# A change to a kernel

A Trainium2 kernel in raw Bass. Each change is traced through the code before it is run; then its result is given, and at the end why.

## The inputs

From the reference program:

~~~python
kernel_name = 'mk_macaron_d1_jaxref_r8_d8ef2b'
_drawn_inputs = setup_inputs
def setup_inputs(seed: int=0):
    np.random.seed(seed)
    _w = jnp.asarray
    def _L0_attn_setup():
        import jax, jax.numpy as jnp
        import numpy as np
        D_MODEL = 128
        N_HEADS = 16
        D_HEAD = D_MODEL // N_HEADS
        BATCH = 2
        SEQ = 256
        key = jax.random.key(seed)
        ks = jax.random.split(key, 5)
        s = 1.0 / np.sqrt(D_MODEL)
        return {'x': jax.random.normal(ks[0], (BATCH, SEQ, D_MODEL), dtype=jnp.float32), 'W_qkv': jax.random.normal(ks[1], (3 * D_MODEL, D_MODEL), dtype=jnp.float32) * s, 'b_qkv': jax.random.normal(ks[2], (3 * D_MODEL,), dtype=jnp.float32) * 0.01, 'W_out': jax.random.normal(ks[3], (D_MODEL, D_MODEL), dtype=jnp.float32) * s, 'b_out': jax.random.normal(ks[4], (D_MODEL,), dtype=jnp.float32) * 0.01}
    _L0_attn_in = _L0_attn_setup()
    def _L0_ffn_setup():
        import jax, jax.numpy as jnp
        import numpy as np
        B, S, D = (2, 256, 128)
        H, E, P, K = (8, 8, 128, 2)
        SCALE = 1.0 / np.sqrt(P)
        def _get_sel_gate(x, w, route_scale):
            logits = jnp.einsum('bsd,ed->bse', x, w).astype(jnp.float32)
            raw = logits.reshape(x.shape[0], x.shape[1], H, E)
            probs = jax.nn.sigmoid(raw)
            vals, idx = jax.lax.top_k(probs, K)
            vals = vals / jnp.clip(vals.sum(-1, keepdims=True), 1e-09)
            vals = vals * route_scale
            gate = (jax.nn.one_hot(idx, E, dtype=vals.dtype) * vals[..., None]).sum(-2)
            return gate
        key = jax.random.key(seed)
        ks = jax.random.split(key, 8)
        std = 1.0 / np.sqrt(D)
        return {'x': jax.random.normal(ks[0], (B, S, D), jnp.float32), 'q_w': jax.random.normal(ks[1], (H * P, D), jnp.float32) * std, 'k_w': jax.random.normal(ks[2], (H * P, D), jnp.float32) * std, 'v_w': jax.random.normal(ks[3], (H * E, D, P), jnp.float32) * std, 'o_w': jax.random.normal(ks[4], (H * E, P, D), jnp.float32) * (1.0 / np.sqrt(H * P)), 'sel_v_w': jax.random.normal(ks[5], (H * E, D), jnp.float32) * std, 'sel_o_w': jax.random.normal(ks[6], (H * E, D), jnp.float32) * std, 'route_scale': jnp.ones((1,), jnp.float32)}
    _L0_ffn_in = _L0_ffn_setup()
    _d = {'L0_attn_x': _L0_attn_in['x'], 'L0_attn_W_qkv': _L0_attn_in['W_qkv'], 'L0_attn_b_qkv': _L0_attn_in['b_qkv'], 'L0_attn_W_out': _L0_attn_in['W_out'], 'L0_attn_b_out': _L0_attn_in['b_out'], 'L0_ffn_q_w': _L0_ffn_in['q_w'], 'L0_ffn_k_w': _L0_ffn_in['k_w'], 'L0_ffn_v_w': _L0_ffn_in['v_w'], 'L0_ffn_o_w': _L0_ffn_in['o_w'], 'L0_ffn_sel_v_w': _L0_ffn_in['sel_v_w'], 'L0_ffn_sel_o_w': _L0_ffn_in['sel_o_w'], 'L0_ffn_route_scale': _L0_ffn_in['route_scale']}
    _x0 = _d['L0_attn_x']
    _d['L0_attn_x'] = jax.random.normal(jax.random.fold_in(jax.random.key(seed), 1), (4, 512, 128), dtype=_x0.dtype)
    del _x0
    return _d
def setup_inputs(seed=0):
    import zlib
    import numpy as np
    out = dict(_drawn_inputs(seed))
    spreads = {}
    factors = {'L0_attn_b_qkv': 5.929, 'L0_attn_b_out': 5.428}
    for name, (base, spread) in spreads.items():
        noise = np.random.default_rng([zlib.crc32(name.encode()), seed]).standard_normal(out[name].shape)
        drawn = base * np.exp(spread * noise) if base else spread * noise
        out[name] = jnp.asarray(drawn.astype(out[name].dtype))
    for name, factor in factors.items():
        out[name] = (out[name] * factor).astype(out[name].dtype)
    return out
~~~

## The kernel

This version passes the check below. Parts that the changes do not touch are left out, as marked.

~~~python
from contextlib import ExitStack
import numpy as np
import concourse.bass as bass
# ... lines 4 to 9 stand in the diff
B, S, D = 4, 512, 128
P = 128
QT = S // P
H, E = 8, 8
HE = H * E
G = 4
NH, DH = 16, 8
NG, GH = 4, 4
R = 32
LN_EPS = 1e-5
# ... lines 20 to 26 stand in the diff
    def then(self, ins):
        ins.then_inc(self.sem, 1)
        self.done += 1
        return ins
    def settle(self):
        self.eng.wait_ge(self.sem, self.base + self.done)
    def link(self, ins):
        self.then(ins)
        self.settle()
    def enter(self, i, per):
        self.before, self.per = self.done + 0, per
        self.base, self.done = i * per + self.before, 0
    def leave(self, trips):
        assert self.done == self.per, (self.done, self.per)
        self.base, self.done = 0, self.before + trips * self.per
def macaron_kernel(nc, x, W_qkv, b_qkv, W_out, b_out, q_w, k_w, v_w, o_w, sel_v_w, sel_o_w, route_scale, out):
    ctx = ExitStack()
    with ctx:
        def sb(name, shape, dt=F32, at=ctx):
            return at.enter_context(nc.sbuf_tensor(name, shape, dt))
        def sem(name):
            return ctx.enter_context(nc.semaphore(name))
# ... lines 49 to 52 left out
        ident = sb("ident", [P, P])
        selT = sb("selT", [D, 2 * HE])
        wqs = sb("wqs", [D, NG, P])
        wks = sb("wks", [D, NG, P])
        wvT = sb("wvT", [D, NH * DH])
        woT = sb("woT", [NH * DH, D])
        bvb = sb("bvb", [P, NH * DH])
        bout = sb("bout", [1, D])
        bst = sb("bst", [P, 2 * NG + 2])
        ones = sb("ones", [1, P])
        thr = sb("thr", [P, E])
        rsb = sb("rsb", [P, 2 * H])
# ... lines 65 to 72 stand in the diff
        tick = sb("tick", [P, 1])
        ptick = sb("ptick", [P, 1])
        ve = sb("ve", [P, QT])
        rstd = sb("rstd", [P, QT])
        xT = sb("xT", [D, S])
        xhl = sb("xhl", [D, 2, S], F32R)
        gate = sb("gate", [P, QT, 2 * HE])
        gn = sb("gn", [P, 2, QT, E])
# ... lines 81 to 83 left out
        base = ExitStack()
        with base:
            qhl = sb("qhl", [D, 2, S], F32R, base)
            chl = sb("chl", [P, 2, S], F32R, base)
            vv = sb("vv", [P, 2, QT, P], F32, base)
            pt = sb("pt", [P, QT, S], F32, base)
            pp = sb("pp", [P, 2, S], F32, base)
            vt = sb("vt", [P, 2, G * P], F32, base)
            ot = sb("ot", [P, 2, G * D], F32, base)
# ... lines 93 to 106 stand in the diff
            raw = sb("raw", [P, 4, E, P], F32, base)
            qraw = sb("qraw", [P, H, D], F32, base)
            kraw = sb("kraw", [P, H, D], F32, base)
            wraw = sb("wraw", [P, 3, D], F32, base)
            woraw = sb("woraw", [P, D], F32, base)
            selraw = sb("selraw", [P, D], F32, base)
            braw = sb("braw", [1, 3 * D], F32, base)
            rsraw = sb("rsraw", [1, 1], F32, base)
            brow = sb("brow", [1, 2 * NG + 2, P], F32, base)
            bvrow = sb("bvrow", [1, NH * DH], F32, base)
            mf = sb("mf", [P, H, D], F32, base)
        bank = [ctx.enter_context(nc.psum_tensor(f"bank{i}", [P, 512], F32)) for i in range(8)]
        gb = bank[0:4]
# ... lines 120 to 125 stand in the diff
        raw_free = sem("raw_free")
        ones_set = sem("ones_set")
        ident_set = sem("ident_set")
        pool_own = sem("pool_own")
# ... lines 130 to 142 left out
        xt_ready = sem("xt_ready")
        lg_mm = sem("lg_mm")
        lg_exp = sem("lg_exp")
# ... lines 146 to 157 left out
        c_lo = sem("c_lo")
# ... lines 159 to 166 left out
        o_dve = sem("o_dve")
        v_fold = sem("v_fold")
        o_acc = sem("o_acc")
        x_ffn = sem("x_ffn")
# ... lines 171 to 184 stand in the diff
        on_ready = sem("on_ready")
        ont_mm = sem("ont_mm")
        ont_ready = sem("ont_ready")
        proj_mm = sem("proj_mm")
        x_mha = sem("x_mha")
# ... lines 190 to 198 left out
        def _(sp):
# ... lines 200 to 209 left out
            for n in range(2 * H):
                if n >= 4:
                    sp.wait_ge(raw_free, n - 3)
                src = (wv_v, wo_v)[n % 2][:, (n // 2) * E:(n // 2 + 1) * E, :]
                sp.dma_start(raw[:, n % 4], src).then_inc(experts_in[n % 4], 16)
            sp.dma_start(xs[:, QT:, :], x_v[:, QT:, :]).then_inc(x_rest, 16)
            with sp.Fori(0, B) as b:
                sp.wait_ge(x_ffn, b + (B + 2))
                sp.dma_start(out_v[:, bass.ts(b, QT), :], xs[:, bass.ts(b, QT), :]).then_inc(stored, 16)
            sp.wait_ge(stored, 16 * B)
        @block.tensor
        def _(pe):
            mm, tr = nc.tensor.matmul, nc.tensor.transpose
            def split3(o, hi, lo, rhi, rlo):
# ... lines 224 to 239 stand in the diff
            tr(bank[0][:, 0:P], selraw[:], ident[:])
            tr(bank[0][:, P:2 * P], woraw[:], ident[:]).then_inc(tr_small, 1)
            for t in range(3):
                last = tr(bank[1][:, t * P:(t + 1) * P], wraw[:, t, :], ident[:])
            last.then_inc(tr_small, 1)
            for h in range(H):
                last = mm(bank[2 + h // 4][:, (h % 4) * P:(h % 4 + 1) * P], qraw[:, h, :], kraw[:, h, :],
                          start=True, stop=True)
            last.then_inc(mh_mm, 1)
            pe.wait_ge(ones_set, 1)
            pe.wait_ge(setup_rows, 1)
            for c in range(2 * NG + 2):
# ... lines 252 to 258 stand in the diff
                n = 4 * f + b
                t = 8 * f + b
                q, s_, u = 8 * n, UNITS * n, UNITS * n
                def query(h):
                    if h >= 2:
                        pe.wait_ge(c_lo, q + h - 1)
                    if h == 4:
                        pe.wait_ge(lg_exp, t + 2)
                    split3(qc[:], mh[:, 0, h, :], mh[:, 1, h, :], xhl[:, 0, :], xhl[:, 1, :]).then_inc(q_mm, 1)
                def score(h, k):
                    i = QT * h + k
                    if k == 0:
                        pe.wait_ge(q_lo, q + h + 1)
                    if i >= 2:
                        pe.wait_ge(s_exp, s_ + i - 1)
                    c = slice(k * P, (k + 1) * P)
                    split3(sbk[i % 2][:], qhl[:, 0, c], qhl[:, 1, c], xhl[:, 0, :], xhl[:, 1, :]).then_inc(s_mm, 1)
                def values(h, k, half):
                    i = QT * h + k
                    c = slice(k * P, (k + 1) * P)
                    done, free = ((v0_mm, v_act), (v1_mm, v_dve))[half]
                    if i >= 1:
                        pe.wait_ge(free, u + i)
                    e = slice(h * E + half * G, h * E + (half + 1) * G)
                    split3(gb[half][:], xhl[:, 0, c], xhl[:, 1, c], wv[:, 0, e, :], wv[:, 1, e, :]).then_inc(done, 1)
                def transposes(h, k):
                    i = QT * h + k
                    pe.wait_ge(s_exp, s_ + i + 1)
                    if i >= 1:
                        pe.wait_ge((pt_dve, pt_act)[(i - 1) % 2], 16 * n + (i - 1) // 2 + 1)
                    for c in range(QT):
                        last = tr(tb[:, c * P:(c + 1) * P], pp[:, i % 2, c * P:(c + 1) * P], ident[:])
                    last.then_inc(t_mm, 1)
                def context(h):
                    pe.wait_ge(pt_act, 16 * n + 2 * h + 2)
                    pe.wait_ge(pt_dve, 16 * n + 2 * h + 2)
                    pe.wait_ge(v_fold, u + QT * (h + 1))
                    if h < H - 1:
                        pe.wait_ge(q_lo, q + h + 2)
                    for c in range(QT):
                        last = mm(qc[:], vv[:, h % 2, c, :], pt[:, c, :], start=(c == 0), stop=(c == QT - 1))
                    last.then_inc(av_mm, 1)
                def outputs(h, k, half):
                    i = QT * h + k
                    c = slice(k * P, (k + 1) * P)
                    done, free = ((o0_mm, o_act), (o1_mm, o_dve))[half]
                    if k == 0 and half == 0:
                        pe.wait_ge(c_lo, q + h + 1)
                    if i == 0 and half == 0:
                        pe.wait_ge(x_ffn, n + 1)
                    if i >= 1:
                        pe.wait_ge(free, u + i)
# ... lines 311 to 313 left out
                if f == 1:
                    pe.wait_ge(x_mha, B + 1)
# ... lines 316 to 319 left out
                for h in range(H):
                    more, past = h < H - 1, h >= 1
                    for k in range(QT):
# ... lines 323 to 326 left out
                        score(h, k)
# ... lines 328 to 333 left out
                        if past and k == 0:
                            outputs(h - 1, k, 0)
                        if k == QT - 1:
                            transposes(h, k)
# ... lines 338 to 344 stand in the diff
                for k in range(QT):
                    outputs(H - 1, k, 0)
                    outputs(H - 1, k, 1)
            def mha_stage(b):
# ... lines 349 to 436 stand in the diff
            with pe.Fori(0, B) as b:
                ffn_stage(0, b)
            with pe.Fori(0, B) as b:
                mha_stage(b)
            with pe.Fori(0, B) as b:
                ffn_stage(1, b)
# ... lines 443 to 454 stand in the diff
                                  scale=-FFN_SCALE)
            last.then_inc(mh_scaled, 1)
            prep(0)
            prep_exp(0)
            for n in range(2 * H):
# ... lines 460 to 462 left out
                activation(w[:, 0, h * E:(h + 1) * E, :], raw[:, n % 4], ACT.Copy).then_inc(act_setup, 1)
            def ffn_stage(f, b):
# ... lines 465 to 467 left out
                def query(h):
                    act.wait_ge(q_mm, q + h + 1)
                    activation(qhl[:, 0, :], qc[:], ACT.Copy).then_inc(q_hi, 1)
                def context(h):
                    act.wait_ge(av_mm, q + h + 1)
                    activation(chl[:, 0, :], qc[:], ACT.Copy).then_inc(c_hi, 1)
                def values(h, k):
# ... lines 475 to 478 left out
                    for e in range(G):
                        last = activation(vt[:, i % 2, e * P:(e + 1) * P], gb[0][:, e * P:(e + 1) * P], ACT.Copy,
                                          scale=gate[:, k, h * E + e:h * E + e + 1])
                    last.then_inc(v_act, 1)
                def softmax(h, k):
                    i = QT * h + k
                    act.wait_ge(s_min, u + i + 1)
                    if i >= 2:
                        act.wait_ge(t_mm, u + i - 1)
                    activation(pp[:, i % 2, :], sbk[i % 2][:], ACT.Exp, bias=nmin[:, h % 2, k:k + 1], scale=-1.0,
                               accum_out=den[:, h % 2, k:k + 1]).then_inc(s_exp, 1)
                def copy_pt(h, k):
                    i = QT * h + k
                    act.wait_ge(t_mm, u + i + 1)
                    if k == 1 and h >= 1:
                        act.wait_ge(av_mm, q + h)
                    activation(pt[:, :, k * P:(k + 1) * P], tb[:].rearrange("p (c q) -> p c q", c=QT),
                               ACT.Copy).then_inc(pt_act, 1)
                def outputs(h, k):
# ... lines 498 to 504 left out
                    for e in range(G):
                        last = activation(o[:, e * D:(e + 1) * D], gb[2][:, e * D:(e + 1) * D], ACT.Copy,
                                          scale=gn[:, h % 2, k, e:e + 1])
                    last.then_inc(o_act, 1)
                act.wait_ge(prep_done, t + 1)
                if f == 1:
                    act.wait_ge(x_mha, B + 1)
# ... lines 512 to 514 left out
                for h in range(H):
                    more, past = h < H - 1, h >= 1
                    for k in range(QT):
# ... lines 518 to 526 left out
                        if k == 2:
                            copy_pt(h, 1)
                        if (h, k) == (3, 0):
                            prep(t + 1)
                        if (h, k) == (3, 2):
                            prep_exp(t + 1)
                    copy_pt(h, QT - 1)
                    context(h)
                for k in range(QT):
                    outputs(H - 1, k)
            def mha_stage(b):
# ... lines 538 to 562 stand in the diff
                        act.wait_ge(ott_mm, NG * b + g)
                    activation(oT[:], tb[:], ACT.Copy).then_inc(ot_ready, 1)
# ... lines 565 to 586 stand in the diff
                mha_stage(b)
            with act.Fori(0, B) as b:
                ffn_stage(1, b)
        @block.vector
        def _(dve):
            v = nc.vector
# ... lines 593 to 599 stand in the diff
                for k in range(QT):
                    last = v.bn_stats(st[:, k, :], xs[:, nb * QT + k, :])
                own.link(last)
                v.memset(tick[:], 0.0)
                for k in range(QT):
                    last = v.bn_aggr(mv[:, k, :], st[:, k, :])
                last.then_inc(mv_ready, 1)
            def normalise(n, nb):
                dve.wait_ge(rstd_ready, n + 1)
                for k in range(QT):
                    last = v.tensor_scalar(xn[:, k, :], xs[:, nb * QT + k, :], mv[:, k, 0:1], rstd[:, k:k + 1],
                                           ALU.subtract, ALU.mult)
                last.then_inc(xn_ready, 1)
            def sigmoids(n):
                dve.wait_ge(lg_exp, n + 1)
# ... lines 615 to 632 left out
            def gates(n):
                sigmoids(n)
                ranks(*range(1, E))
                weights()
            def commit(free):
# ... lines 638 to 640 left out
                v.tensor_tensor(xhl[:, 1, :], xT[:], xhl[:, 0, :].bitcast(F32), ALU.subtract).then_inc(prep_done, 1)
# ... lines 642 to 644 left out
            v.memset(wqs[:], 0.0)
            v.memset(wks[:], 0.0)
            for e in range(E):
                v.memset(thr[:, e:e + 1], float(e - (E - 3)))
            own.link(v.memset(brow[:], 0.0))
            v.tensor_copy(ones[:], ones[:]).then_inc(ones_set, 1)
            v.memset(gsum[:], 0.0).then_inc(x_mha, 1)
            dve.wait_ge(x_first, 16)
            statistics(0)
            normalise(0, 0)
            dve.wait_ge(small_in, SMALL)
            heads = braw[:].rearrange("p (h c) -> p h c", h=NH)
# ... lines 657 to 665 stand in the diff
            dve.wait_ge(tr_small, 2)
            v.tensor_copy(selT[:], bank[0][:, 0:P]).then_inc(sel_ready, 1)
            v.tensor_copy(woT[:], bank[0][:, P:2 * P])
# ... lines 669 to 675 stand in the diff
            v.tensor_copy(bst[:], bank[4][:, 0:2 * NG + 2])
            v.tensor_copy(bvb[:], bank[5][:, 0:NH * DH])
            v.tensor_copy(rsb[:, 0:H], bank[5][:, P:P + 1].to_broadcast([P, H]))
            own.link(v.tensor_scalar_mul(rsb[:, H:2 * H], bank[5][:, P:P + 1].to_broadcast([P, H]), 0.5))
            dve.wait_ge(mh_scaled, 1)
            own.link(v.tensor_copy(mh[:, 0, :, :], mf[:]))
            v.tensor_tensor(mh[:, 1, :, :], mf[:], mh[:, 0, :, :].bitcast(F32), ALU.subtract)
            gates(0)
            for n in range(2 * H):
# ... lines 685 to 687 left out
                v.tensor_tensor(w[:, 1, h * E:(h + 1) * E, :], raw[:, n % 4],
                                w[:, 0, h * E:(h + 1) * E, :].bitcast(F32), ALU.subtract).then_inc(raw_free, 1)
            commit(lambda: None)
            dve.wait_ge(x_rest, 16)
            def ffn_stage(f, b):
# ... lines 693 to 696 left out
                def query(h):
                    dve.wait_ge(q_hi, q + h + 1)
                    v.tensor_tensor(qhl[:, 1, :], qc[:], qhl[:, 0, :].bitcast(F32), ALU.subtract).then_inc(q_lo, 1)
                def context(h):
                    dve.wait_ge(c_hi, q + h + 1)
                    v.tensor_tensor(chl[:, 1, :], qc[:], chl[:, 0, :].bitcast(F32), ALU.subtract).then_inc(c_lo, 1)
                def row_max(h, k):
                    i = QT * h + k
                    dve.wait_ge(s_mm, u + i + 1)
                    v.tensor_reduce(nmin[:, h % 2, k:k + 1], sbk[i % 2][:], AX.X, ALU.min).then_inc(s_min, 1)
                def values(h, k):
# ... lines 708 to 710 left out
                    for e in range(G):
                        o = vt[:, i % 2, e * P:(e + 1) * P]
                        last = v.scalar_tensor_tensor(o, gb[1][:, e * P:(e + 1) * P],
                                                      gate[:, k, h * E + G + e:h * E + G + e + 1], o, ALU.mult, ALU.add)
                    last.then_inc(v_dve, 1)
                def outputs(h, k):
# ... lines 717 to 722 left out
                    for e in range(G):
                        o = row[:, e * D:(e + 1) * D]
                        last = v.scalar_tensor_tensor(o, gb[3][:, e * D:(e + 1) * D],
                                                      gn[:, h % 2, k, G + e:G + e + 1], o, ALU.mult, ALU.add)
                    last.then_inc(o_dve, 1)
                def copy_pt(h, k):
                    i = QT * h + k
                    dve.wait_ge(t_mm, u + i + 1)
                    if k == 0 and h >= 1:
                        dve.wait_ge(av_mm, q + h)
                    v.tensor_copy(pt[:, :, k * P:(k + 1) * P], tb[:].rearrange("p (c q) -> p c q", c=QT))\
                        .then_inc(pt_dve, 1)
# ... lines 735 to 740 left out
                if f == 1:
                    dve.wait_ge(x_mha, B + 1)
# ... lines 743 to 745 left out
                for h in range(H):
# ... lines 747 to 757 left out
                    if h == 1:
                        dve.wait_ge(x_ffn, n + 1)
# ... lines 760 to 769 left out
                    context(h)
                commit(lambda: dve.wait_ge(gn_ready, q + H))
                for k in range(QT):
                    outputs(H - 1, k)
            def mha_stage(b):
                t = B + b
                m = MU * b
# ... lines 777 to 837 stand in the diff
            own.leave(B)
            with dve.Fori(0, B) as b:
                own.enter(b, FFN_OWN)
                ffn_stage(1, b)
            own.leave(B)
        @block.gpsimd
        def _(pool):
            g_ = nc.gpsimd
            own = Chain(pool, pool_own)
            PREP = 1
            def rstd_(n):
                pool.wait_ge(mv_ready, n + 1)
                own.link(g_.tensor_tensor(ve[:], mv[:, :, 1], eps[:], ALU.add))
                g_.tensor_tensor(rstd[:], ve[:], ph[:], ALU.pow).then_inc(rstd_ready, 1)
# ... lines 852 to 854 left out
            g_.memset(ptick[:], 0.0).then_inc(x_ffn, 1)
            pool.wait_ge(ones_set, 1)
            rstd_(0)
            def ffn_stage(f, b):
# ... lines 859 to 861 left out
                def fold_values(h, k):
# ... lines 863 to 868 left out
                    g_.tensor_tensor(vv[:, h % 2, k, :], a[:, 0:P], a[:, P:2 * P], ALU.add).then_inc(v_fold, 1)
                def add_outputs(h, k):
                    i = QT * h + k
                    pool.wait_ge(o_dve, u + i + 1)
                    g_.tensor_tensor(acc[:, k, :], acc[:, k, :], ot[:, i % 2, :], ALU.add).then_inc(o_acc, 1)
                for k in range(QT):
                    fold_values(0, k)
                for h in range(H):
# ... lines 877 to 881 left out
                    if h == 1:
                        rstd_(t + 1)
                for k in range(QT):
                    add_outputs(H - 1, k)
                pool.wait_ge(o_acc, (UNITS - QT) * (n + 1))
                own.link(g_.tensor_tensor(acc[:, :, 0:2 * D], acc[:, :, 0:2 * D], acc[:, :, 2 * D:4 * D], ALU.add))
                own.link(g_.tensor_tensor(acc[:, :, 0:D], acc[:, :, 0:D], acc[:, :, D:2 * D], ALU.add))
                xb = xs[:, bass.ts(b, QT), :]
                g_.tensor_tensor(xb, xb, acc[:, :, 0:D], ALU.add).then_inc(x_ffn, 1)
            FFN_OWN = UNITS + PREP + 2
            with pool.Fori(0, B) as b:
# ... lines 893 to 901 stand in the diff
                ffn_stage(1, b)
            own.leave(B)
_INS = ["L0_attn_x", "L0_attn_W_qkv", "L0_attn_b_qkv", "L0_attn_W_out", "L0_attn_b_out", "L0_ffn_q_w", "L0_ffn_k_w",
        "L0_ffn_v_w", "L0_ffn_o_w", "L0_ffn_sel_v_w", "L0_ffn_sel_o_w", "L0_ffn_route_scale"]
# ... lines 906 to 918 left out
~~~

## The check

Each version is built for the chip and then run in the instruction-level simulator with its race detector on. The run must end, and the outputs must be finite and agree with the reference within bounds. A version can fail by a data race, a semaphore race, a deadlock, NaN or inf, wrong values, a read of memory that it has not written, or a refusal by the build. The simulator fills memory that was never written with NaN and refuses most reads of bytes that still belong to an earlier tile.

## Change 1, to the kernel above

~~~diff
--- before.py
+++ after.py
@@ -4,6 +4,7 @@
 from concourse import mybir
 F32 = mybir.dt.float32
 F32R = mybir.dt.float32r
+BF16 = mybir.dt.bfloat16
 ALU = mybir.AluOpType
 ACT = mybir.ActivationFunctionType
 AX = mybir.AxisListType
@@ -20,7 +21,11 @@
 FFN_SCALE = 1.0 / float(np.sqrt(P))
 MHA_SCALE = 1.0 / float(np.sqrt(DH))
 UNITS = H * QT
-MU = NG * QT * GH
+GU = QT * GH
+MU = NG * GU
+RING = 3
+LAG = 24
+STEPS = MU + LAG
 class Chain:
     def __init__(self, eng, sem):
         self.eng, self.sem, self.done, self.base = eng, sem, 0, 0
@@ -65,8 +70,8 @@
         ph = sb("ph", [P, QT])
         eps = sb("eps", [P, QT])
         xn = sb("xn", [P, QT, D])
-        cnt = sb("cnt", [P, QT * 2 * H, E])
-        cmp_ = sb("cmp", [P, QT * 2 * H, E])
+        cnt = sb("cnt", [P, QT * 2 * H, E], BF16)
+        cmp_ = sb("cmp", [P, QT * 2 * H, E], BF16)
         gsum = sb("gsum", [P, QT * 2 * H])
         st = sb("st", [P, QT, 6])
         mv = sb("mv", [P, QT, 2])
@@ -93,14 +98,13 @@
             acc = sb("acc", [P, QT, G * D], F32, base)
         base = ExitStack()
         with base:
-            qk = sb("qk", [P, 2, 2, S], F32R, base)
+            qk = sb("qk", [P, RING, 2, S], F32R, base)
             vext = sb("vext", [P, QT, NH, R], F32, base)
-            pm = sb("pm", [P, GH, S], F32, base)
-            ptm = sb("ptm", [P, GH, QT, P], F32, base)
-            qkf = sb("qkf", [P, 2, S], F32, base)
+            pm = sb("pm", [P, 2 * GH, S], F32, base)
+            mmax = sb("mmax", [P, 2, QT, GH], F32, base)
+            mrow = sb("mrow", [P, QT, GH, R], F32R, base)
             oT = sb("oT", [P, S], F32, base)
             oN = sb("oN", [P, QT, NH, DH], F32, base)
-            mmax = sb("mmax", [P, GH], F32, base)
             mrd = sb("mrd", [P, QT, GH], F32, base)
         base = ExitStack()
         with base:
@@ -120,6 +124,7 @@
         sbk = bank[4:6]
         tb = bank[6]
         qc = bank[7]
+        kc = bank[5]
         x_first = sem("x_first")
         x_rest = sem("x_rest")
         small_in = sem("small_in")
@@ -171,14 +176,17 @@
         mv_mm = sem("mv_mm")
         vext_ready = sem("vext_ready")
         qk_mm = sem("qk_mm")
-        qkf_ready = sem("qkf_ready")
+        qk_hi = sem("qk_hi")
+        qk_masked = sem("qk_masked")
         qk_ready = sem("qk_ready")
         ms_mm = sem("ms_mm")
         m_max = sem("m_max")
+        m_split = sem("m_split")
+        m_tr = sem("m_tr")
+        m_added = sem("m_added")
+        mrow_set = sem("mrow_set")
+        mb_mm = sem("mb_mm")
         m_exp = sem("m_exp")
-        mt_mm = sem("mt_mm")
-        mpt_act = sem("mpt_act")
-        mpt_dve = sem("mpt_dve")
         mav_mm = sem("mav_mm")
         ot_ready = sem("ot_ready")
         ott_mm = sem("ott_mm")
@@ -224,16 +232,15 @@
                 mm(o, hi, rhi, start=True, stop=False)
                 mm(o, hi, rlo, start=False, stop=False)
                 return mm(o, lo, rhi, start=False, stop=True)
-            def prep_transpose(n, free):
+            def prep_transpose(n, at=qc):
                 pe.wait_ge(xn_ready, n + 1)
-                free()
-                for k in range(QT):
-                    last = tr(qc[:, k * P:(k + 1) * P], xn[:, k, :], ident[:])
+                for k in range(QT):
+                    last = tr(at[:, k * P:(k + 1) * P], xn[:, k, :], ident[:])
                 last.then_inc(xt_mm, 1)
-            def prep_logits(n):
+            def prep_logits(n, at=qc):
                 pe.wait_ge(xt_ready, n + 1)
                 for k in range(QT):
-                    last = mm(qc[:, k * P:(k + 1) * P], xT[:, k * P:(k + 1) * P], selT[:], start=True, stop=True)
+                    last = mm(at[:, k * P:(k + 1) * P], xT[:, k * P:(k + 1) * P], selT[:], start=True, stop=True)
                 last.then_inc(lg_mm, 1)
             pe.wait_ge(small_in, SMALL)
             pe.wait_ge(ident_set, 1)
@@ -252,7 +259,7 @@
                 mm(bank[4][:, c:c + 1], brow[0:1, c, :], ones[0:1, 0:1], start=True, stop=True)
             mm(bank[5][:, 0:NH * DH], ones[0:1, :], bvrow[0:1, :], start=True, stop=True)
             mm(bank[5][:, P:P + 1], ones[0:1, :], rsraw[0:1, :], start=True, stop=True).then_inc(rows_mm, 1)
-            prep_transpose(0, lambda: None)
+            prep_transpose(0)
             pe.wait_ge(sel_ready, 1)
             prep_logits(0)
             def ffn_stage(f, b):
@@ -338,7 +345,8 @@
                         if past:
                             outputs(h - 1, k, 1)
                         if (h, k) == (3, 0):
-                            prep_transpose(t + 1, lambda: pe.wait_ge(c_lo, q + 3))
+                            pe.wait_ge(c_lo, q + 3)
+                            prep_transpose(t + 1)
                         if (h, k) == (3, 1):
                             prep_logits(t + 1)
                     context(h)
@@ -349,88 +357,97 @@
                 t = B + b
                 m = MU * b
                 def stack(g):
-                    for c, w in enumerate((wqs, wks)):
-                        n = 2 * g + c
-                        if n >= 1:
-                            pe.wait_ge(qkf_ready, 2 * NG * b + n)
-                        mm(qc[:], w[:, g, :], xT[:], start=True, stop=True).then_inc(qk_mm, 1)
+                    if g >= 1:
+                        pe.wait_ge(qk_ready, 2 * NG * b + 2 * g)
+                    mm(qc[:], wqs[:, g, :], xT[:], start=True, stop=True).then_inc(qk_mm, 1)
+                    mm(kc[:], wks[:, g, :], xT[:], start=True, stop=True).then_inc(qk_mm, 1)
                 def score(i):
-                    g, k, j = i // (QT * GH), i // GH % QT, i % GH
-                    if i % (QT * GH) == 0:
+                    g, k, j = i // GU, i // GH % QT, i % GH
+                    if i % GU == 0:
                         pe.wait_ge(qk_ready, 2 * NG * b + 2 * g + 2)
-                    if i >= GH:
-                        pe.wait_ge(m_exp, m + i - GH + 1)
+                    if i >= 3:
+                        pe.wait_ge(m_max, m + i - 2)
                     r = slice(R * j, R * j + R)
-                    mm(bank[j][:], qk[r, g % 2, 0, k * P:(k + 1) * P], qk[r, g % 2, 1, :],
+                    mm(bank[i % 3][:], qk[r, g % RING, 0, k * P:(k + 1) * P], qk[r, g % RING, 1, :],
                        start=True, stop=True).then_inc(ms_mm, 1)
-                def transposes(i):
-                    pe.wait_ge(m_exp, m + i + 1)
+                def maxima(g):
+                    pe.wait_ge(m_split, NG * b + g + 1)
+                    for k in range(QT):
+                        last = tr(kc[:, k * P:(k + 1) * P],
+                                  mrow[:, k, :, :].rearrange("p j r -> p (j r)").bitcast(F32), ident[:])
+                    last.then_inc(m_tr, 1)
+                def score_t(i):
+                    g, c, j = i // GU, i // GH % QT, i % GH
+                    if i % GU == 0:
+                        pe.wait_ge(m_added, NG * b + g + 1)
                     if i >= 2:
-                        pe.wait_ge((mpt_act, mpt_dve)[i % 2], MU // 2 * b + i // 2)
-                    for c in range(QT):
-                        last = tr(sbk[i % 2][:, c * P:(c + 1) * P], pm[:, i % GH, c * P:(c + 1) * P], ident[:])
-                    last.then_inc(mt_mm, 1)
-                def context(g, k):
-                    a = QT * g + k
-                    pe.wait_ge(mpt_act, MU // 2 * b + GH // 2 * (a + 1))
-                    pe.wait_ge(mpt_dve, MU // 2 * b + GH // 2 * (a + 1))
-                    if k == 0 and g == 0:
+                        pe.wait_ge(m_exp, m + i - 1)
+                    r = slice(R * j, R * j + R)
+                    mm(bank[3 + i % 2][:], qk[r, g % RING, 1, c * P:(c + 1) * P], qk[r, g % RING, 0, :],
+                       start=True, stop=True).then_inc(mb_mm, 1)
+                def context(a):
+                    g, c = a // QT, a % QT
+                    pe.wait_ge(m_exp, m + GH * (a + 1))
+                    if c == 0 and g == 0:
                         pe.wait_ge(vext_ready, b + 1)
-                    if k == 0 and g >= 1:
+                    if c == 0 and g >= 1:
                         pe.wait_ge(ot_ready, NG * b + g)
-                    for c in range(QT):
-                        for j in range(GH):
-                            last = mm(tb[R * j:R * j + R, k * P:(k + 1) * P], vext[:, c, GH * g + j, :],
-                                      ptm[:, j, c, :], start=(c == 0), stop=(c == QT - 1), skip_group_check=True)
+                    for j in range(GH):
+                        last = mm(tb[R * j:R * j + R, :], vext[:, c, GH * g + j, :], pm[:, (GH * a + j) % (2 * GH), :],
+                                  start=(c == 0), stop=(c == QT - 1), skip_group_check=True)
                     last.then_inc(mav_mm, 1)
                 def out_transposes(g):
                     pe.wait_ge(ot_ready, NG * b + g + 1)
-                    if g < NG - 1:
-                        pe.wait_ge(qkf_ready, 2 * NG * b + 2 * min(g + 2, NG))
+                    if g >= 1:
+                        pe.wait_ge(on_ready, NG * b + g)
                     for k in range(QT):
                         last = tr(qc[:, k * P:(k + 1) * P], oT[:, k * P:(k + 1) * P], ident[:])
                     last.then_inc(ott_mm, 1)
-                pe.wait_ge(xt_ready, t + 1)
-                pe.wait_ge(lg_exp, t + 1)
                 pe.wait_ge(prep_done, t + 1)
                 pe.wait_ge(x_ffn, B + 1)
                 pe.wait_ge(x_mha, b + 1)
                 for k in range(QT):
-                    last = mm(qc[:, k * P:(k + 1) * P], xT[:, k * P:(k + 1) * P], wvT[:], start=True, stop=True)
+                    last = mm(bank[3][:, k * P:(k + 1) * P], xT[:, k * P:(k + 1) * P], wvT[:], start=True, stop=True)
                 last.then_inc(mv_mm, 1)
-                pe.wait_ge(vext_ready, b + 1)
                 stack(0)
-                LEAD = 3
-                for i in range(LEAD):
-                    score(i)
-                for i in range(MU):
-                    g, u = i // (QT * GH), i % (QT * GH)
-                    if i + LEAD < MU:
-                        score(i + LEAD)
-                    transposes(i)
-                    if i % GH == 0 and i >= GH:
-                        a = i // GH - 1
-                        context(a // QT, a % QT)
-                    if g >= 1 and u == 3:
-                        out_transposes(g - 1)
-                    if g < NG - 1 and u == 6:
+                for s in range(STEPS):
+                    g, w = s // GU, s % GU
+                    i = s - LAG
+                    if s < MU:
+                        score(s)
+                    if i == 0:
+                        pe.wait_ge(vext_ready, b + 1)
+                    if i >= 0:
+                        score_t(i)
+                    if i >= GH and i % GH == 2:
+                        context(i // GH - 1)
+                    if g < NG - 1 and w == 10:
                         if g >= 1:
-                            pe.wait_ge(on_ready, NG * b + g)
+                            pe.wait_ge(m_added, NG * b + g)
                         stack(g + 1)
-                    if g == NG - 1 and u == 6:
-                        prep_transpose(t + 1, lambda: pe.wait_ge(on_ready, NG * b + NG - 1))
-                    if g == NG - 1 and u == 9:
-                        prep_logits(t + 1)
-                context(NG - 1, QT - 1)
-                pe.wait_ge(lg_exp, t + 2)
+                    if 1 <= g <= NG and w == 3:
+                        if g < NG:
+                            pe.wait_ge(qk_ready, 2 * NG * b + 2 * g + 2)
+                        else:
+                            pe.wait_ge(lg_exp, t + 2)
+                        maxima(g - 1)
+                    if g >= 2 and w == 14:
+                        pe.wait_ge(qk_ready, 2 * NG * b + 2 * min(g + 2, NG))
+                        out_transposes(g - 2)
+                    if s == 55:
+                        pe.wait_ge(m_added, NG * b + 3)
+                        prep_transpose(t + 1, kc)
+                    if s == 59:
+                        prep_logits(t + 1, kc)
+                context(NG * QT - 1)
                 out_transposes(NG - 1)
                 pe.wait_ge(on_ready, NG * b + NG)
                 for k in range(QT):
-                    last = tr(sbk[0][:, k * P:(k + 1) * P], oN[:, k, :, :].rearrange("p h d -> p (h d)"), ident[:])
+                    last = tr(bank[0][:, k * P:(k + 1) * P], oN[:, k, :, :].rearrange("p h d -> p (h d)"), ident[:])
                 last.then_inc(ont_mm, 1)
                 pe.wait_ge(ont_ready, b + 1)
                 for k in range(QT):
-                    o = sbk[1][:, k * P:(k + 1) * P]
+                    o = bank[1][:, k * P:(k + 1) * P]
                     mm(o, oT[:, k * P:(k + 1) * P], woT[:], start=True, stop=False)
                     last = mm(o, ones[0:1, :], bout[0:1, :], start=False, stop=True)
                 last.then_inc(proj_mm, 1)
@@ -443,12 +460,12 @@
         @block.scalar
         def _(act):
             activation = nc.scalar.activation
-            def prep(n):
+            def prep(n, at=qc):
                 act.wait_ge(xt_mm, n + 1)
-                activation(xT[:], qc[:], ACT.Copy).then_inc(xt_ready, 1)
-            def prep_exp(n):
+                activation(xT[:], at[:], ACT.Copy).then_inc(xt_ready, 1)
+            def prep_exp(n, at=qc):
                 act.wait_ge(lg_mm, n + 1)
-                activation(xn[:].rearrange("p t d -> p (t d)"), qc[:], ACT.Exp, scale=-1.0).then_inc(lg_exp, 1)
+                activation(xn[:].rearrange("p t d -> p (t d)"), at[:], ACT.Exp, scale=-1.0).then_inc(lg_exp, 1)
             act.wait_ge(mh_mm, 1)
             for h in range(2):
                 last = activation(mf[:, 4 * h:4 * h + 4, :].rearrange("p h d -> p (h d)"), bank[2 + h][:], ACT.Copy,
@@ -538,25 +555,17 @@
                 t = B + b
                 m = MU * b
                 def stack(g):
+                    if g >= RING:
+                        act.wait_ge(mb_mm, m + GU * (g - RING + 1))
                     for c in range(2):
-                        n = 2 * g + c
-                        act.wait_ge(qk_mm, 2 * NG * b + n + 1)
-                        if n >= 2:
-                            act.wait_ge(qk_ready, 2 * NG * b + n - 1)
-                        activation(qkf[:, c, :], qc[:], ACT.Identity,
-                                   bias=bst[:, c * NG + g:c * NG + g + 1]).then_inc(qkf_ready, 1)
+                        act.wait_ge(qk_mm, 2 * NG * b + 2 * g + c + 1)
+                        activation(qk[:, g % RING, c, :], (qc, kc)[c][:], ACT.Identity,
+                                   bias=bst[:, c * NG + g:c * NG + g + 1]).then_inc(qk_hi, 1)
                 def softmax(i):
-                    act.wait_ge(m_max, m + i + 1)
-                    if i >= GH:
-                        act.wait_ge(mt_mm, m + i - GH + 1)
-                    activation(pm[:, i % GH, :], bank[i % GH][:], ACT.Exp,
-                               bias=mmax[:, i % GH:i % GH + 1], scale=-1.0).then_inc(m_exp, 1)
-                def copy_pt(i):
-                    act.wait_ge(mt_mm, m + i + 1)
-                    if i >= GH:
-                        act.wait_ge(mav_mm, QT * NG * b + i // GH)
-                    activation(ptm[:, i % GH, :, :].rearrange("p c q -> p (c q)"), sbk[i % 2][:],
-                               ACT.Copy).then_inc(mpt_act, 1)
+                    act.wait_ge(mb_mm, m + i + 1)
+                    if i >= 2 * GH:
+                        act.wait_ge(mav_mm, QT * NG * b + i // GH - 1)
+                    activation(pm[:, i % (2 * GH), :], bank[3 + i % 2][:], ACT.Exp).then_inc(m_exp, 1)
                 def copy_out(g):
                     act.wait_ge(mav_mm, QT * NG * b + QT * (g + 1))
                     if g >= 1:
@@ -565,22 +574,22 @@
                 act.wait_ge(x_ffn, B + 1)
                 act.wait_ge(x_mha, b + 1)
                 stack(0)
-                for i in range(MU):
-                    g, u = i // (QT * GH), i % (QT * GH)
-                    softmax(i)
-                    if i % 2 == 1:
-                        copy_pt(i - 1)
-                    if g >= 1 and u == 1:
-                        copy_out(g - 1)
-                    if g < NG - 1 and u == 7:
+                for s in range(STEPS):
+                    g, w = s // GU, s % GU
+                    i = s - LAG
+                    if i >= 0:
+                        softmax(i)
+                    if g < NG - 1 and w == 11:
                         stack(g + 1)
-                    if g == NG - 1 and u == 7:
-                        prep(t + 1)
-                    if g == NG - 1 and u == 10:
-                        prep_exp(t + 1)
+                    if g >= 2 and w == 12:
+                        copy_out(g - 2)
+                    if s == 56:
+                        prep(t + 1, kc)
+                    if s == 60:
+                        prep_exp(t + 1, kc)
                 copy_out(NG - 1)
                 act.wait_ge(ont_mm, b + 1)
-                activation(oT[:], sbk[0][:], ACT.Copy).then_inc(ont_ready, 1)
+                activation(oT[:], bank[0][:], ACT.Copy).then_inc(ont_ready, 1)
             with act.Fori(0, B) as b:
                 ffn_stage(0, b)
             with act.Fori(0, B) as b:
@@ -593,7 +602,7 @@
             own = Chain(dve, dve_own)
             PREP = 12 + 3 * (E - 1)
             FFN_OWN = PREP + H
-            MHA_OWN = PREP + 3 * NG
+            MHA_OWN = PREP + 2 * NG
             M = QT * 2 * H
             pr = xn[:].rearrange("p t (g e) -> p (t g) e", e=E)
             def statistics(nb):
@@ -657,9 +666,10 @@
             for r in range(3):
                 c = slice(DH * r, DH * r + DH)
                 v.tensor_scalar_mul(brow[0:1, 0:NG, :].rearrange("p g (j r) -> p (g j) r", j=GH)[:, :, c],
-                                    heads[:, :, 0:DH], -MHA_SCALE)
+                                    heads[:, :, 0:DH], MHA_SCALE)
                 v.tensor_copy(brow[0:1, NG:2 * NG, :].rearrange("p g (j r) -> p (g j) r", j=GH)[:, :, c],
                               heads[:, :, DH:2 * DH])
+            v.memset(brow[0:1, NG:2 * NG, :].rearrange("p g (j r) -> p (g j) r", j=GH)[:, :, 3 * DH:3 * DH + 2], -1.0)
             v.memset(brow[0:1, 2 * NG, :].rearrange("p (j r) -> p j r", j=GH)[:, :, 2 * DH:3 * DH], -1.0)
             v.memset(brow[0:1, 2 * NG + 1, :].rearrange("p (j r) -> p j r", j=GH)[:, :, DH:2 * DH], -1.0)
             v.tensor_copy(bvrow[:].rearrange("p (h c) -> p h c", h=NH), heads[:, :, 2 * DH:3 * DH]).then_inc(setup_rows, 1)
@@ -669,7 +679,7 @@
             wh = bank[1][:, 0:3 * P].rearrange("p (h c) -> p h c", h=NH)
             for r in range(3):
                 c = slice(DH * r, DH * r + DH)
-                v.tensor_scalar_mul(wqs[:].rearrange("p g (j r) -> p (g j) r", j=GH)[:, :, c], wh[:, :, 0:DH], -MHA_SCALE)
+                v.tensor_scalar_mul(wqs[:].rearrange("p g (j r) -> p (g j) r", j=GH)[:, :, c], wh[:, :, 0:DH], MHA_SCALE)
                 v.tensor_copy(wks[:].rearrange("p g (j r) -> p (g j) r", j=GH)[:, :, c], wh[:, :, DH:2 * DH])
             v.tensor_copy(wvT[:].rearrange("p (h c) -> p h c", h=NH), wh[:, :, 2 * DH:3 * DH])
             dve.wait_ge(rows_mm, 1)
@@ -777,61 +787,68 @@
                 nb = (b + 1) % B
                 def stack(g):
                     for c in range(2):
-                        dve.wait_ge(qkf_ready, 2 * NG * b + 2 * g + c + 1)
-                        if g >= 2:
-                            dve.wait_ge(ms_mm, m + QT * GH * (g - 1))
-                        o = qk[:, g % 2, c, :]
-                        own.link(v.tensor_copy(o, qkf[:, c, :]))
-                        v.scalar_tensor_tensor(o, o.bitcast(F32), bst[:, 2 * NG + c:2 * NG + c + 1], qkf[:, c, :],
-                                               ALU.mult, ALU.add).then_inc(qk_ready, 1)
+                        dve.wait_ge(qk_masked, 2 * NG * b + 2 * g + c + 1)
+                        o = qk[:, g % RING, c, :]
+                        v.scalar_tensor_tensor(o, (qc, kc)[c][:], bst[:, c * NG + g:c * NG + g + 1], o.bitcast(F32),
+                                               ALU.add, ALU.add).then_inc(qk_ready, 1)
                 def row_max(i):
                     dve.wait_ge(ms_mm, m + i + 1)
-                    v.tensor_reduce(mmax[:, i % GH:i % GH + 1], bank[i % GH][:], AX.X, ALU.min).then_inc(m_max, 1)
-                def copy_pt(i):
-                    dve.wait_ge(mt_mm, m + i + 1)
-                    if i >= GH:
-                        dve.wait_ge(mav_mm, QT * NG * b + i // GH)
-                    v.tensor_copy(ptm[:, i % GH, :, :].rearrange("p c q -> p (c q)"), sbk[i % 2][:])\
-                        .then_inc(mpt_dve, 1)
+                    if i % GU == 0 and i >= 2 * GU:
+                        dve.wait_ge(m_split, NG * b + i // GU - 1)
+                    v.tensor_reduce(mmax[:, i // GU % 2, i // GH % QT, i % GH:i % GH + 1], bank[i % 3][:], AX.X, ALU.max)\
+                        .then_inc(m_max, 1)
+                def split_maxima(g):
+                    dve.wait_ge(m_max, m + GU * (g + 1))
+                    own.link(v.tensor_copy(mrow[:, :, :, 3 * DH], mmax[:, g % 2, :, :]))
+                    v.tensor_tensor(mrow[:, :, :, 3 * DH + 1], mmax[:, g % 2, :, :],
+                                    mrow[:, :, :, 3 * DH].bitcast(F32), ALU.subtract).then_inc(m_split, 1)
+                def add_maxima(g):
+                    dve.wait_ge(m_tr, NG * b + g + 1)
+                    o = qk[:, g % RING, 0, :]
+                    v.tensor_tensor(o, o.bitcast(F32), kc[:], ALU.add).then_inc(m_added, 1)
                 def over_sums(g):
                     dve.wait_ge(ott_mm, NG * b + g + 1)
                     o = qc[:].rearrange("p (k j r) -> p k j r", k=QT, j=GH)
                     own.link(v.reciprocal(mrd[:], o[:, :, :, DH]))
                     v.tensor_tensor(oN[:, :, GH * g:GH * g + GH, :], o[:, :, :, 0:DH],
                                     mrd[:].unsqueeze(3).to_broadcast([P, QT, GH, DH]), ALU.mult).then_inc(on_ready, 1)
-                dve.wait_ge(x_ffn, B + 1)
-                v.memset(vext[:, :, :, DH:DH + 1], 1.0)
-                v.memset(vext[:, :, :, DH + 1:R], 0.0)
                 dve.wait_ge(mv_mm, b + 1)
-                v.tensor_tensor(vext[:, :, :, 0:DH], qc[:].rearrange("p (k h c) -> p k h c", k=QT, h=NH),
+                v.tensor_tensor(vext[:, :, :, 0:DH], bank[3][:].rearrange("p (k h c) -> p k h c", k=QT, h=NH),
                                 bvb[:].rearrange("p (h c) -> p h c", h=NH).unsqueeze(1).to_broadcast([P, QT, NH, DH]),
                                 ALU.add).then_inc(vext_ready, 1)
                 stack(0)
-                for i in range(MU):
-                    g, u = i // (QT * GH), i % (QT * GH)
-                    row_max(i)
-                    if i % 2 == 0 and i >= 2:
-                        copy_pt(i - 1)
-                    if g >= 1 and u == 4:
-                        over_sums(g - 1)
-                    if g < NG - 1 and u == 8:
+                for s in range(STEPS):
+                    g, w = s // GU, s % GU
+                    if s < MU:
+                        row_max(s)
+                    if g < NG - 1 and w == 13:
                         stack(g + 1)
-                    if g == 2 and u == 6:
+                    if g < NG and w == GU - 1:
+                        if g == 0:
+                            dve.wait_ge(mrow_set, 1)
+                        split_maxima(g)
+                    if 1 <= g <= NG and w == 4:
+                        add_maxima(g - 1)
+                    if s == MU + 4:
+                        gates(t + 1)
+                    if g >= 3 and w == 0:
+                        over_sums(g - 3)
+                    if s == 22:
                         statistics(nb)
-                    if g == 2 and u == 12:
+                    if s == 34:
                         normalise(t + 1, nb)
-                    if g == NG - 1 and u == 11:
-                        gates(t + 1)
-                copy_pt(MU - 1)
                 over_sums(NG - 1)
                 commit(lambda: None)
                 dve.wait_ge(proj_mm, b + 1)
                 xb = xs[:, bass.ts(b, QT), :]
-                v.tensor_tensor(xb, xb, sbk[1][:].rearrange("p (k d) -> p k d", k=QT), ALU.add).then_inc(x_mha, 1)
+                v.tensor_tensor(xb, xb, bank[1][:].rearrange("p (k d) -> p k d", k=QT), ALU.add).then_inc(x_mha, 1)
             with dve.Fori(0, B) as b:
                 own.enter(b, FFN_OWN)
                 ffn_stage(0, b)
             own.leave(B)
+            dve.wait_ge(x_ffn, B + 1)
+            own.link(v.memset(vext[:, :, :, DH:DH + 1], 1.0))
+            own.link(v.memset(vext[:, :, :, DH + 1:R], 0.0))
             with dve.Fori(0, B) as b:
                 own.enter(b, MHA_OWN)
                 mha_stage(b)
@@ -893,9 +910,23 @@
                 own.enter(b, FFN_OWN)
                 ffn_stage(0, b)
             own.leave(B)
+            pool.wait_ge(x_ffn, B + 1)
+            g_.memset(mrow[:], 0.0).then_inc(mrow_set, 1)
+            def mha_stage(b):
+                def mask(g):
+                    for c in range(2):
+                        pool.wait_ge(qk_hi, 2 * NG * b + 2 * g + c + 1)
+                        o = qk[:, g % RING, c, :]
+                        g_.tensor_tensor(o, o.bitcast(F32), bst[:, 2 * NG + c:2 * NG + c + 1].to_broadcast([P, S]),
+                                         ALU.mult).then_inc(qk_masked, 1)
+                mask(0)
+                mask(1)
+                rstd_(B + b + 1)
+                mask(2)
+                mask(3)
             with pool.Fori(0, B) as b:
                 own.enter(b, PREP)
-                rstd_(B + b + 1)
+                mha_stage(b)
             own.leave(B)
             with pool.Fori(0, B) as b:
                 own.enter(b, FFN_OWN)
~~~

### Trace

1. The diff, in order.
   - Constants: `BF16`, `GU=16`, `MU=64`, `RING=3`, `LAG=24`, `STEPS=88`.
   - `cnt`, `cmp_` become bf16.
   - Overlay: `qk` has 3 slots, `pm` has 8, `mrow` is new, `mmax` is larger; `ptm`, `qkf` go.
   - `kc = bank[5]`; semaphores `qk_hi`, `qk_masked`, `m_split`, `m_tr`, `m_added`, `mrow_set`, `mb_mm` come in and four go.
   - Prep helpers take a bank.
   - PE `mha_stage`: row-major scores for maxima, then transposed scores, then context.
   - ACT: `stack`, `softmax`, schedule.
   - DVE: bias rows, scale sign, `MHA_OWN`, `stack`, `split_maxima`, `add_maxima`, hoisted `vext` memsets.
   - Pool: `mrow` memset and `mask`.

2. Space. The new overlay is 12288+8192+16384+128+2048+2048+2048+64 = 43200 B, and the old one was 41040 B. The halved `cnt` and `cmp_` return 2048 B, so net growth is 112 B. Visible plus implied persistent tensors (two 64 KiB weight stores, `xs` 8192, `mh` 8192, `xhl` 4096, five 2 KiB tensors, `cnt` and `cmp_` at 1 KiB each and the small ones) come to about 168300 B. The sum is near 211500 B against about 208 KiB. Lines 49 to 52 and 81 to 83 are unseen, so this is approximate, but it fits.

3. Algebra. Does the hi/lo split survive? ACT writes hi = round(qc+bias), Pool multiplies by 0 or -1, and DVE writes `(qc + bias) + o`, giving the value or value-hi. That equals the old result. K rows 24 and 25 have zero weights and bias -1.0; q rows 24 and 25 start at 0, so first-pass scores are untouched. `add_maxima` adds transposed `mrow`, hi in row 24 and lo in row 25. The second pass yields score - max, so `Exp` without bias is bounded. Both q weights and q bias changed sign, and `ALU.min` became `ALU.max`: consistent.

4. Layout. `score_t` has k as stationary, so its output is [keys of tile c, 512 queries]. `context` contracts keys with `vext[:, c, ...]` into `tb[32j:32j+32, :]`, with start at c=0 and stop at c=3. Per the Trainium skill's PSUM page, the start clears bits by bank × quadrant, so the four heads, one quadrant each, do not disturb one another.

5. PSUM reuse. `score(i)` writes bank i%3 after `m_max` ≥ m+i-2, which is the maximum of i-3. `score_t(i)` writes bank 3+i%2 after `m_exp` ≥ m+i-1, which is the exp of i-2. Bank 3 also holds V; at s=24 `vext_ready` is awaited first. The first scores of iteration b+1 follow `x_mha`, which follows the reads of banks 0 and 1. Do row tiles meet in one bank? Adjacent scores use different banks and reuse waits for a read, as the PSUM page of the Trainium skill demands.

6. Bank 5 (`kc`) has many users. Stack(1) at s=10 waits `qk_ready` 2; maxima(0) at 19 waits 4; stack(2) at 26 waits `m_added` 1; maxima(1) at 35 waits `qk_ready` 6; stack(3) at 42 waits `m_added` 2; maxima(2) at 51 waits 8; prep at 55 waits `m_added` 3; logits at 59 wait `xt_ready`; maxima(3) at 67 waits `lg_exp` t+2. Every reader is covered. The next iteration's stack(0) comes after `prep_done` and `x_mha`.

7. Bank 7 (`qc`). Stacks end at s=42. out_transposes(0) at 46 waits `qk_ready` 8, and each later one waits `on_ready` of the one before. Closed.

8. `qk` ring. Group 3 reuses slot 0; ACT waits `mb_mm` m+16, all transposed scores of group 0. Pool and DVE writes follow through `qk_hi` and `qk_masked`. `add_maxima(g)` overwrites q after all 16 row maxima of g, hence after its first-pass reads. DVE's earlier q write is ordered by `qk_ready`, PE, then `ms_mm`.

9. `mrow` and `mmax`. Split(1) at s=31 rewrites `mrow`; DVE already waited `m_tr` 1 at s=20. `row_max(32)` waits `m_split` 1 before reusing `mmax` slot 0. The other `mrow` columns come from Pool's memset; DVE waits `mrow_set`. The pair inside the split is separated by `own.link`.

10. `pm`. softmax(8) waits `mav_mm` 1, context(0), issued at i=6. softmax(63) waits 14, meaning context(13), which holds slots 52 to 55. Right.

11. Deadlock? DVE add_maxima(0) at s=20 needs PE s=19, which needs split(0) at DVE s=15 and stack(1) at 13. PE s=24 needs DVE 20. ACT stack(3) at s=43 needs score_t(15) at 39. copy_out(0) at 44 needs context(3) at i=18, s=42; context(4) at s=46 needs that copy. Later: copy_out(1) at 60 after context(7) at 58, context(8) at 62; copy_out(2) at 76 after context(11) at 74, context(12) at 78. over_sums at 48, 64, 80 follow transposes at 46, 62; the one at 80 follows 78. On DVE at s=68 `add_maxima(3)` precedes `gates`, whose exp is ACT s=60. No cycle.

12. Pool order. mask(2) sits behind `rstd_`, which needs statistics at DVE s=22, while stack(2) on DVE is at 29. normalise at 34 precedes PE prep at 55. The one link equals PREP.

13. Chain counts. Split and over_sums give 2 links per group, so 2*NG. The two hoisted links fall after `leave` and before `enter`, which folds `done` into `before`. The asserts hold.

14. Hoisted memsets. `vext` overlays FFN buffers, and DVE waits `x_ffn` ≥ B+1 first, as Pool does for `mrow`. Later iterations rewrite columns 0:DH only, after `mv_mm`, itself after `x_mha`. Columns 8 to 31 stay.

15. Removed PE waits on `xt_ready` and `lg_exp`: `prep_done` t+1 follows DVE's `lg_exp` wait and covers both. ACT's xT overwrite at s=56 follows stack(3) on in-order PE.

16. bf16 counts are integers up to 7, exact. The lines using `cmp_` in `weights` are unseen; if it held probabilities, gates would round. `gsum` stays fp32. Legality: Pool touches SBUF only, and each new DVE op has one PSUM input. On a memset of an F32R tile the Trainium skill does not say.

17. Weighing: no fault is established. The riskiest new access is the shared `kc` bank, closed by `pe.wait_ge(m_added, NG * b + g)` and the `qk_ready`/`lg_exp` waits before `maxima`. Residual doubt lies in the unseen bf16 use and tight space. The forecast is a pass.

Verdict before the run: it passes the check (chance of passing: 83 in 100).

### Result

The version was refused by the build.

~~~text
AssertionError: memset: ap has dtype dt.float32r, which MEMSET cannot write (the compiler back end fails NEFF generation with NCC_IXCG864, an ISA check); memset a float32 bitcast of the access pattern instead, ap.bitcast(dt.float32), which fills it with the constant's float32 bits (a float32r matmul truncates the low 12 mantissa bits of whatever the tile holds)
  line 947, in kernel: macaron_kernel(nc, *args, out)
  line 860, in macaron_kernel: @block.gpsimd
  line 914, in _: g_.memset(mrow[:], 0.0).then_inc(mrow_set, 1)
~~~

## Trying a fix

The message refuses a MEMSET whose access pattern has dtype float32r, and its line 914 is `g_.memset(mrow[:], 0.0).then_inc(mrow_set, 1)`; line 860 is the Pool block around it. The change allocates `mrow` as `[P, QT, GH, R]` in `F32R` and adds this memset over it. Step 16 raised a memset of an F32R tile but left it undecided. Only the type of the write is at fault: the zeros are needed, because `split_maxima` fills columns 24 and 25 alone and `maxima` transposes all 32. A float32 bitcast at the memset supplies them and keeps `mrow` F32R for the high-part copy. Retyping the tile would lose that rounding. The other printed memsets, `vext` and `brow` among them, write tiles printed as F32 or defaulting to it.

~~~diff
--- before.py
+++ after.py
@@ -912,5 +912,5 @@
             own.leave(B)
             pool.wait_ge(x_ffn, B + 1)
-            g_.memset(mrow[:], 0.0).then_inc(mrow_set, 1)
+            g_.memset(mrow[:].bitcast(F32), 0.0).then_inc(mrow_set, 1)
             def mha_stage(b):
                 def mask(g):
~~~

The memset now writes float32 zeros over the same bytes, the form the message asks for, and zero has the same bits in both types. Counts, space and order stay as they were. The build stopped inside the Pool block, so `mask`, the Pool `leave` assert and the whole simulated run are still untested. The waits on the shared banks and the `qk` ring recount as closed; the left-out uses of the bf16 `cmp_` remain the main doubt. Chance of passing: 83 in 100.

The patched version passed the check.

The run confirms the bitcast: the whole program was built and simulated, and it passed; the patched version was not run on a chip. So the `mask` code, the Pool `leave` asserts after line 914 (the one before that line had already held) and the left-out uses of the bf16 `cmp_`, which the forecast had as untested, are covered by this check. The patch cures the fault, adds no order and gives up no part of the change.

## Why change 1 failed

The rule that decides is about an operand's type: MEMSET cannot write a float32r access pattern. It comes from the build's message, not from the code, and it is tested as the instruction is built, so no semaphore, bank or schedule takes part.

Before the change the printed lines never met it. The float32r tiles `qk`, `qhl` and `chl` were filled by copies, activations and arithmetic, and the printed memsets wrote F32 tiles.

On a chip. The build refuses this version, so no program exists and nothing reaches a chip.

The trace in hindsight. Step 16 reached the place: it named "a memset of an F32R tile" and left the question open, having tested legality only for Pool's reach and for the number of PSUM inputs. Step 17 then wrote "no fault is established" and kept only the unseen bf16 use and the space as doubts. Its forecast of a pass thus took the fill as legal without support.

The printed code gave a reason to doubt it: the new line is the first printed one to pair memset with F32R, so no earlier line of the passing kernel vouched for it. Step 9 also met this memset and asked only about its order.

The arithmetic of step 2 recounts correctly: 43200 B, 41040 B and 112 B net. Two wordings slip without consequence: the "slots 52 to 55" of step 10 are units, held in slots 4 to 7 of `pm`, and against step 16 the two operations of `split_maxima` have no PSUM input at all.

To carry over. When a change adds a memset, or retypes a tile that one fills, look up the dtype of the access pattern that it writes; a float32r access pattern is refused, while the float32 bitcast of it is accepted. More generally, where no passing line pairs an instruction with the dtype that it now writes, its legality is still open, and the forecast should count that as a doubt.
